# A change to a kernel

A Trainium2 kernel in raw Bass. Each change is traced through the code before it is run; then its result is given, and at the end why.

## The inputs

The reference program's inputs, by name, type and shape:

~~~text
L0_attn_x: float32 [2, 1024, 128]
L0_attn_ln_l_g: float32 [128]
L0_attn_ln_l_b: float32 [128]
L0_attn_ln_g_g: float32 [128]
L0_attn_ln_g_b: float32 [128]
L0_attn_wl_in: float32 [384, 128]
L0_attn_bl_in: float32 [384]
L0_attn_wl_out: float32 [128, 128]
L0_attn_bl_out: float32 [128]
L0_attn_wg_in: float32 [384, 128]
L0_attn_bg_in: float32 [384]
L0_attn_wg_out: float32 [128, 128]
L0_attn_bg_out: float32 [128]
L0_ffn_index_b: int32 [256]
L0_ffn_index_t: int32 [256]
L0_ffn_sw1: float32 [64, 128]
L0_ffn_sb1: float32 [64]
L0_ffn_sw2: float32 [64, 128]
L0_ffn_sb2: float32 [64]
L0_ffn_sw3: float32 [128, 64]
L0_ffn_sb3: float32 [128]
L0_ffn_s_ln_g: float32 [64]
L0_ffn_s_ln_b: float32 [64]
L0_ffn_sg_w: float32 [1, 128]
L0_ffn_sg_b: float32 [1]
L0_ffn_eg_w: float32 [8, 128]
L0_ffn_eg_b: float32 [8]
L0_ffn_exp_bias: float32 [8]
L0_ffn_ew1: float32 [8, 64, 128]
L0_ffn_eb1: float32 [8, 64]
L0_ffn_ew2: float32 [8, 64, 128]
L0_ffn_eb2: float32 [8, 64]
L0_ffn_ew3: float32 [8, 128, 64]
L0_ffn_eb3: float32 [8, 128]
L0_ffn_sel_ln_g: float32 [64]
L0_ffn_sel_ln_b: float32 [64]
L1_attn_w_q: float32 [16, 64, 128]
L1_attn_w_k: float32 [16, 64, 128]
L1_attn_w_v: float32 [16, 64, 128]
L1_attn_w_o: float32 [128, 1024]
L1_ffn_gate_w: float32 [128, 8]
L1_ffn_w1: float32 [8, 128, 512]
L1_ffn_b1: float32 [8, 512]
L1_ffn_w2: float32 [8, 512, 128]
L1_ffn_b2: float32 [8, 128]
L2_attn_ln_w: float32 [2, 128]
L2_attn_ln_b: float32 [2, 128]
L2_attn_Wk: float32 [2, 128, 128]
L2_attn_Wv: float32 [2, 128, 128]
L2_attn_Wr: float32 [2, 128, 128]
L2_attn_Wo: float32 [2, 128, 128]
L2_ffn_wg1: float32 [128, 32]
L2_ffn_bg1: float32 [32]
L2_ffn_wg2: float32 [32, 8]
L2_ffn_w_in: float32 [8, 128, 256]
L2_ffn_w_out: float32 [8, 256, 128]
L3_attn_Wq: float32 [16, 128, 8]
L3_attn_Wk: float32 [16, 128, 8]
L3_attn_Wv: float32 [16, 128, 8]
L3_attn_gn_weight: float32 [128]
L3_attn_gn_bias: float32 [128]
L3_attn_Wout: float32 [128, 128]
L3_ffn_Wg: float32 [128, 8]
L3_ffn_W1: float32 [8, 128, 256]
L3_ffn_b1: float32 [8, 256]
L3_ffn_W2: float32 [8, 256, 128]
L3_ffn_b2: float32 [8, 128]
~~~

## The kernel

This version passes the check below. Parts that the changes do not touch are left out, as marked.

~~~python
from contextlib import ExitStack
import concourse.bass as bass
from concourse import mybir
F32 = mybir.dt.float32
I32 = mybir.dt.int32
BF16 = mybir.dt.bfloat16
ALU = mybir.AluOpType
ACT = mybir.ActivationFunctionType
AX = mybir.AxisListType
P = 128
D = 128
B = 2
# ... lines 13 to 15 left out
GT = 4
# ... lines 17 to 22 left out
        self.eng, self.sem, self.base, self.k, self.turn, self.per = eng, sem, 0, 0, None, 0
# ... lines 24 to 26 left out
        at = self.base + self.k
# ... lines 28 to 61 left out
    def counted(self, name, total):
        if name not in self.shared:
            self.shared[name] = [self.sem(name), 0]
        sem, start = self.shared[name]
        self.shared[name][1] += total
        return Signal(sem, start)
# ... lines 68 to 72 left out
    at, out = 0, []
# ... lines 74 to 125 left out
        self.sem, self.start = sem, start
    def at(self, n):
        return self.start + n
# ... lines 129 to 202 left out
class Moe:
# ... lines 204 to 226 left out
    def finished(self):
        if self.sparse is None:
            return self.y_used.sem, self.y_used.at(NG * NE)
        return self.sparse.y_out.sem, self.sparse.y_out.at(self.sparse.BLOCKS)
# ... lines 231 to 408 left out
                tiles = slice(g0 * GT if r else 0, g1 * GT)
                act.wait_ge(s.gap.sem, s.gap.at(r + 1))
                act.activation(k.route[:, 5, tiles, :], k.route[:, 4, tiles, :], ACT.Exp).then_inc(s.ratio.sem, 1)
        if g and nxt is not None:
            if i == s.front_unit(g):
                front_out(act, k, nxt.norm, g - 1, **nxt.norm.affine)
            if isinstance(nxt, Moe) and nxt.gate == "gelu" and i == 4 * nf + 1:
                moe_glow_out(act, k, nxt, g - 1)
    if s.sparse is not None:
        sparse_scalar(act, k, s, s.sparse)
def moe_vector(dve, st, k, s):
    w, nf, S, nxt = s.w, s.nf, s.units, s.nxt
    dve.wait_ge(w.loaded, w.loads)
    if s.lead:
        moe_gates(dve, st, k, s, 0, 1)
    elif s.solo:
        front_stats(dve, st, k, 0, 1)
        front_rows(dve, k, s.norm, 0)
        front_stats(dve, st, k, 1, NG)
        for g in range(1, NG):
            front_rows(dve, k, s.norm, g)
        moe_top(dve, st, k, s, 0, 1, 0)
        moe_gates(dve, st, k, s, 0, 1)
    else:
        front_stats(dve, st, k, s.early, NG)
        for g in range(s.early, NG):
            front_rows(dve, k, s.norm, g)
        moe_top(dve, st, k, s, s.early, NG, s.early)
        if s.sparse is not None:
            sparse_masks(dve, st, k, s.sparse)
        moe_gates(dve, st, k, s)
    for g in range(s.groups):
        for e in range(NE):
            if s.sparse is not None and e == 1:
                sparse_places(dve, st, k, s.sparse)
            if s.sparse is not None and e == 2:
                sparse_lists(dve, st, k, s.sparse)
            if s.solo and g == 0 and e == NE - 1:
                moe_top(dve, st, k, s, 1, NG, 1)
            if s.lead and g == 0 and e in (2, 3):
                for late in ((1,), (2, 3))[e - 2]:
                    sparse_join(dve, st, k, s.prior, late)
            if s.lead and g == 0 and e == 4:
                front_stats(dve, st, k, 1, NG)
                for late in range(1, NG):
                    front_rows(dve, k, s.norm, late)
            if s.lead and g == 1 and e == 0:
                moe_top(dve, st, k, s, 1, NG, 1)
            if len(s.batches) > 1 and g == 1 and e == 0:
                moe_gates(dve, st, k, s, 1, NG, 1)
            if w.b2 is not None:
                if e:
                    dve.wait_ge(s.y_used.sem, s.y_used.at(g * NE + e))
                for j in range(GT):
                    t = g * GT + j
                    ins = dve.scalar_tensor_tensor(k.x[:, t, :], w.b2[:, e, :], k.comb[:, t, e:e + 1], k.x[:, t, :],
                                                   ALU.mult, ALU.add)
                st.done(ins)
            elif e:
                dve.wait_ge(s.y_used.sem, s.y_used.at(g * NE + e))
            dve.wait_ge(s.y_mm.sem, s.y_mm.at(g * S + (e + 1) * nf))
            for j in range(GT):
                t = g * GT + j
                ins = dve.scalar_tensor_tensor(k.x[:, t, :], k.ps[:, 2 + e % 4, j * P:(j + 1) * P],
                                               k.comb[:, t, e:e + 1], k.x[:, t, :], ALU.mult, ALU.add)
            ins.then_inc(s.y_used.sem, 1)
            if g and nxt is not None:
                late = 0 if s.lead and g == 1 else 0
                if e == late:
                    front_stats(dve, st, k, g - 1, g, nxt.norm.inner)
                if e == late + 1:
                    front_rows(dve, k, nxt.norm, g - 1, nxt.norm.inner, nxt.norm.plain)
                if e == 6 and isinstance(nxt, Moe):
                    moe_top(dve, st, k, nxt, g - 1, g, g - 1)
        dve.wait_ge(s.y_used.sem, s.y_used.at(g * NE + NE))
        st.done(token_stats(dve, k, g))
    if s.sparse is not None:
        sparse_vector(dve, st, k, s, s.sparse)
class Sparse:
    T0, TS = GT, NT - GT
# ... lines 489 to 495 stand in the diff
    ROWS, TURN, OUT, GLOW, GLOW_OUT, LOGITS, TOP = 22, 23, 24, 25, 26, 27, 28
    MASKS, EXPERTS, MARKS, PLACES, INDEX = 1, 2, (3, 6, 7), 5, 9
    PREFIX, LISTS = 1, 2
    def __init__(self, k, w):
        n, self.w = self.BLOCKS, w
        self.made = k.counted("sparse_made", 8)
# ... lines 502 to 508 stand in the diff
        self.xT_out = k.counted("xT_ready", self.PACKS)
        self.up_mm = k.counted("moe_hidden_mm", n)
        self.hidden = k.counted("moe_hidden", n)
        self.down_mm = k.counted("moe_y_mm", n)
        self.y_out = k.counted("moe_y_used", n)
        self.scattered = k.counted("sparse_scattered", 16 * n)
        self.added = k.counted("sparse_added", NG - 1)
        a = k.arena[:, k.moe_floats:]
        xg, xT, yb, ring, b1, self.gate, src, dst, experts = carve(
            a, (n * P,), (self.XRING * GW,), (n * P,), (self.RING, 2 * 4 * P), (self.RING * 4,), (n,), (n,), (n,), (n,))
        self.xg = xg.rearrange("p (b d) -> p b d", d=P)
        self.xT, self.ring = xT, ring
        self.yb = yb.rearrange("p (b d) -> p b d", d=P)
        self.b1 = b1.rearrange("p (r f) -> p r f", f=4)
        self.src, self.dst, self.experts = src.bitcast(I32), dst.bitcast(I32), experts.bitcast(I32)
        self.y_rows = [k.arena[:, at:at + self.TS * P].rearrange("p (t d) -> p t d", d=P) for at in self.BACK]
        C, E, scratch = self.CHOICES, NE, xg
        (marks, self.lane, self.below, self.ones, self.numbers, self.steps, self.own, self.spare, M, sel) = carve(
            yb, (C, P), (P,), (P,), (P,), (n,), (self.TS,), (C,), (n,), ((self.TS + 1) * E,), (C * E,))
        self.marks, self.M = marks, M.rearrange("p (t e) -> p t e", e=E)
        self.sel = sel.rearrange("p (c t e) -> p c t e", c=2, e=E)
        (self.rhs, hot, place, prod, more, pads, ahead, self.slot, slot_i, block_i, self.block, self.lane_of, self.gates,
         self.count, self.v, self.big, self.none) = carve(
            scratch, (C, 2 * n), (C, n), (self.TS * E,), (C * E,), (E, self.TS), (2, 2 * E), (n, E), (C,), (C,), (C,), (C,),
            (C,), (C,), (n,), (n,), (n,), (n,))
        self.hot, self.more, self.pads, self.ahead = hot, more, pads, ahead
        self.place = place.rearrange("p (t e) -> p t e", e=E)
        self.prod = prod.rearrange("p (c t e) -> p c t e", c=2, e=E)
        self.slot_i, self.block_i = slot_i.bitcast(I32), block_i.bitcast(I32)
    def pack(self, c):
        return min(GT, self.BLOCKS - c * GT)
def sparse_sync(sp, k, m, s):
    w, rows = s.w, s.w.x_rows[1:1 + s.TOKENS, :].rearrange("(t p) d -> p t d", p=P)
    sp.wait_ge(k.consts, 8)
    for g in range(1, NG):
        sp.wait_ge(m.norm.rows.sem, m.norm.rows.at(g + 1))
        if g == 1:
            sp.dma_start(w.x_rows[0:1, :], k.zeros[0:1, 0:2 * D].bitcast(F32)).then_inc(s.stored.sem, 16)
        sp.dma_start(rows[:, (g - 1) * GT:g * GT, :], k.xn[:, g * GT:(g + 1) * GT, :]).then_inc(s.stored.sem, 16)
    sp.wait_ge(s.listed.sem, s.listed.at(s.EXPERTS))
    for b in range(s.BLOCKS):
        r, filled = b % s.RING, s.filled[b % s.RING]
        e = sp.value_load(s.experts[0:1, b:b + 1], min_val=0, max_val=NE - 1)
        if b >= s.RING:
            sp.wait_ge(s.down_mm.sem, s.down_mm.at(b - s.RING + 1))
        sp.dma_start(s.ring[:, r, 0:4 * P], w.w1_in[:, bass.ds(e, 1), :].rearrange("p a f -> p (a f)"))\
            .then_inc(filled.sem, 16)
        sp.dma_start(s.ring[:, r, 4 * P:], w.w2_in[:, bass.ds(e, 1), :, :].rearrange("p a f d -> p (a f d)"))\
            .then_inc(filled.sem, 16)
        sp.dma_start(s.b1[:, r, :], w.b1_in[:, bass.ds(e, 1), :].rearrange("p a f -> p (a f)"))\
            .then_inc(filled.sem, 16)
    sp.wait_ge(s.scattered.sem, s.scattered.at(16 * s.BLOCKS))
    back = w.y_rows[1:1 + 2 * s.TOKENS, :].rearrange("(c t p) d -> c p t d", c=2, p=P)
    for g in range(NG - 1):
        tiles = slice(g * GT, (g + 1) * GT)
        for c in range(2):
            sp.dma_start(s.y_rows[c][:, tiles, :], back[c][:, tiles, :]).then_inc(s.y_in[g].sem, 16)
def sparse_pool(pool, k, m, s):
    def ramp(out, pattern, base, step):
        pool.iota(out, pattern=pattern, base=base, channel_multiplier=step, allow_small_or_imprecise_dtypes=True)\
            .then_inc(s.made.sem, 1)
    pool.wait_ge(m.norm.rows.sem, m.norm.rows.at(1))
    pool.memset(s.below, 1.0).then_inc(s.made.sem, 1)
    pool.memset(s.ones, 1.0).then_inc(s.made.sem, 1)
    pool.wait_ge(s.made.sem, s.made.at(2))
    pool.affine_select(out=s.below, in_=s.below, compare_op=ALU.is_ge, fill=0.0, base=-1, pattern=[[1, P]],
                       channel_multiplier=-1).then_inc(s.made.sem, 1)
    ramp(s.lane, [[1, P]], 0, 0)
    ramp(s.numbers, [[1, s.BLOCKS]], 0, 0)
    ramp(s.steps, [[P, s.TS]], 0, 0)
    ramp(s.own.rearrange("p (c t) -> p c t", c=2), [[s.TOKENS, 2], [P, s.TS]], 1, 1)
    ramp(s.spare, [[P, s.BLOCKS]], 1 + 2 * s.TOKENS, 1)
# ... lines 581 to 589 stand in the diff
            .then_inc(s.scattered.sem, 16)
def sparse_masks(dve, st, k, s):
    R = k.route[:, :, s.T0:, :]
    dve.wait_ge(s.made.sem, s.made.at(8))
    dve.memset(s.M[:, s.TS, :], 0.0)
    dve.memset(s.pads, 0.0)
    dve.tensor_copy(s.sel[:, 1], R[:, 2])
    dve.tensor_tensor(s.sel[:, 0], R[:, 1], R[:, 2], ALU.subtract)
    dve.tensor_copy(s.M[:, 0:s.TS, :], R[:, 1]).then_inc(s.listed.sem, 1)
    dve.wait_ge(s.listed.sem, s.listed.at(s.MASKS))
def sparse_prefix(pe, k, s):
    C = (s.TS + 1) * NE
    flat = s.M.rearrange("p t e -> p (t e)")
    pe.wait_ge(s.made.sem, s.made.at(8))
    pe.wait_ge(s.listed.sem, s.listed.at(s.MASKS))
    pe.matmul(k.ps[:, 7, 0:C], s.below, flat, start=True, stop=False, skip_group_check=True)
    for t in range(s.TS):
        ins = pe.matmul(k.ps[:, 7, (t + 1) * NE:C], s.ones, s.M[:, t, :].unsqueeze(1).broadcast_to([P, s.TS - t, NE]),
                        start=False, stop=(t == s.TS - 1), skip_group_check=True)
    ins.then_inc(s.listing.sem, 1)
def sparse_places(dve, st, k, s):
    n, C, TS = s.BLOCKS, s.CHOICES, s.TS
    dve.wait_ge(s.listing.sem, s.listing.at(s.PREFIX))
    before = k.ps[:, 7, 0:(TS + 1) * NE].rearrange("p (t e) -> p t e", e=NE)
    a, b = s.pads[:, 0, :], s.pads[:, 1, :]
    st.done(dve.tensor_tensor(s.more, before[:, TS, :].unsqueeze(2).broadcast_to([P, NE, TS]),
                              s.steps.unsqueeze(1).broadcast_to([P, NE, TS]), ALU.is_gt))
    st.done(dve.tensor_reduce(a[:, NE:], s.more, AX.X, ALU.add))
    st.done(dve.tensor_tensor(b[:, NE:], a[:, NE:], a[:, NE - 1:2 * NE - 1], ALU.add))
    st.done(dve.tensor_tensor(a[:, NE:], b[:, NE:], b[:, NE - 2:2 * NE - 2], ALU.add))
    st.done(dve.tensor_tensor(b[:, NE:], a[:, NE:], a[:, NE - 4:2 * NE - 4], ALU.add))
    dve.tensor_tensor(s.ahead, s.numbers.unsqueeze(2).broadcast_to([P, n, NE]),
                      b[:, NE:].unsqueeze(1).broadcast_to([P, n, NE]), ALU.is_ge)
    st.done(dve.scalar_tensor_tensor(s.place, b[:, NE - 1:2 * NE - 1].unsqueeze(1).broadcast_to([P, TS, NE]), float(P),
                                     before[:, 0:TS, :], ALU.mult, ALU.add))
    dve.tensor_reduce(s.count, s.ahead, AX.X, ALU.add)
    st.done(dve.tensor_tensor(s.prod, s.sel, s.place.unsqueeze(1).broadcast_to([P, 2, TS, NE]), ALU.mult))
    dve.tensor_scalar(s.experts, s.count, float(NE - 1), None, ALU.min).then_inc(s.listed.sem, 1)
    st.done(dve.tensor_reduce(s.slot, s.prod.rearrange("p c t e -> p (c t) e"), AX.X, ALU.add))
    dve.tensor_tensor(s.prod, s.sel, k.comb[:, s.T0:, :].unsqueeze(1).broadcast_to([P, 2, TS, NE]), ALU.mult)
    st.done(dve.tensor_copy(s.slot_i, s.slot))
    dve.tensor_reduce(s.gates, s.prod.rearrange("p c t e -> p (c t) e"), AX.X, ALU.add)
    st.done(dve.tensor_scalar(s.block_i, s.slot_i, 7, None, ALU.logical_shift_right))
    st.done(dve.tensor_copy(s.block, s.block_i))
    st.done(dve.scalar_tensor_tensor(s.lane_of, s.block, -float(P), s.slot, ALU.mult, ALU.add))
    for q in range(3):
        at = slice(q * C // 3, (q + 1) * C // 3)
        dve.tensor_tensor(s.marks[:, at, :], s.lane_of[:, at].unsqueeze(2).broadcast_to([P, C // 3, P]),
                          s.lane.unsqueeze(1).broadcast_to([P, C // 3, P]), ALU.is_equal).then_inc(s.listed.sem, 1)
        if q == 0:
            st.done(dve.tensor_tensor(s.hot, s.block.unsqueeze(2).broadcast_to([P, C, n]),
                                      s.numbers.unsqueeze(1).broadcast_to([P, C, n]), ALU.is_equal))
            dve.tensor_tensor(s.rhs[:, :, 0:n], s.hot, s.own.unsqueeze(2).broadcast_to([P, C, n]), ALU.mult)\
                .then_inc(s.listed.sem, 1)
            dve.tensor_tensor(s.rhs[:, :, n:], s.hot, s.gates.unsqueeze(2).broadcast_to([P, C, n]), ALU.mult)\
                .then_inc(s.listed.sem, 1)
def sparse_index(pe, k, s):
    C, n = s.CHOICES, s.BLOCKS
    for i in range(C):
        if i % (C // 3) == 0:
            pe.wait_ge(s.listed.sem, s.listed.at(max(s.MARKS[3 * i // C], s.PLACES)))
        ins = pe.matmul(k.ps[:, 7, P:P + 2 * n], s.marks[:, i, :], s.rhs[:, i, :], start=(i == 0), stop=(i == C - 1),
                        skip_group_check=True)
    ins.then_inc(s.listing.sem, 1)
def sparse_lists(dve, st, k, s):
    n = s.BLOCKS
    dve.wait_ge(s.listing.sem, s.listing.at(s.LISTS))
    dve.tensor_copy(s.gate, k.ps[:, 7, P + n:P + 2 * n])
    st.done(dve.tensor_copy(s.v, k.ps[:, 7, P:P + n]))
    dve.tensor_scalar(s.big, s.v, s.TOKENS + 0.5, -float(s.TOKENS), ALU.is_gt, ALU.mult)
    st.done(dve.tensor_scalar(s.none, s.v, 0.0, None, ALU.is_equal))
    st.done(dve.tensor_tensor(s.none, s.none, s.spare, ALU.mult))
    dve.tensor_tensor(s.src, s.v, s.big, ALU.add).then_inc(s.listed.sem, 1)
# ... lines 663 to 671 stand in the diff
            ins = pe.transpose(k.ps[:, 6 + c % 2, j * P:(j + 1) * P], s.xg[:, c * GT + j, :], k.ident[:, :])
        ins.then_inc(s.xT_ps.sem, 1)
    def up(b):
        filled = s.filled[b % s.RING]
        pe.wait_ge(s.xT_out.sem, s.xT_out.at(b // GT + 1))
        pe.wait_ge(filled.sem, filled.at(48 * (b // s.RING + 1)))
        if b < 2:
            pe.wait_ge(m.hidden.sem, m.hidden.at(m.units - 1 + b))
        else:
            pe.wait_ge(s.hidden.sem, s.hidden.at(b - 1))
        for f in range(4):
            ins = pe.matmul(k.ps[:, b % 2, f * P:(f + 1) * P], s.ring[:, b % s.RING, f * P:(f + 1) * P],
                            s.xT[:, b % (s.XRING * GT) * P:(b % (s.XRING * GT) + 1) * P], start=True, stop=True)
        ins.then_inc(s.up_mm.sem, 1)
    def down(b):
        pe.wait_ge(s.hidden.sem, s.hidden.at(b + 1))
        if b < 4:
            pe.wait_ge(m.y_used.sem, m.y_used.at(NE - 3 + b))
        else:
            pe.wait_ge(s.y_out.sem, s.y_out.at(b - 3))
        for f in range(4):
            ins = pe.matmul(k.ps[:, 2 + b % 4, 0:D], m.w.h[:, b % 2, f * P:(f + 1) * P],
                            s.ring[:, b % s.RING, (4 + f) * P:(5 + f) * P], start=(f == 0), stop=(f == 3))
        ins.then_inc(s.down_mm.sem, 1)
    pe.wait_ge(m.logits_out.sem, m.logits_out.at(1))
    pe.wait_ge(s.listed.sem, s.listed.at(s.INDEX))
    rows_in(0)
    rows_in(1)
    up(0)
    for b in range(s.BLOCKS):
        if b + 1 < s.BLOCKS:
            up(b + 1)
        if b % GT == 1 and b // GT + 2 < s.PACKS:
            rows_in(b // GT + 2)
        down(b)
        if b == s.TURN:
            pe.wait_ge(s.xT_out.sem, s.xT_out.at(s.PACKS))
            front_turn(pe, k, m.nxt.norm, 0)
        if isinstance(m.nxt, Moe) and b == s.GLOW:
            moe_glow(pe, k, m.nxt, 0)
        if isinstance(m.nxt, Moe) and b == s.LOGITS:
            moe_logits(pe, k, m.nxt, 0, 1)
    if isinstance(m.nxt, Causal):
        keep_busy(pe, k, 0, 72)
        front_turn(pe, k, m.nxt.norm, 1, 7)
def sparse_scalar(act, k, m, s):
    for b in range(s.BLOCKS):
        act.wait_ge(s.up_mm.sem, s.up_mm.at(b + 1))
        if b < 2:
            act.wait_ge(m.y_mm.sem, m.y_mm.at(m.units - 1 + b))
        else:
            act.wait_ge(s.down_mm.sem, s.down_mm.at(b - 1))
        for f in range(4):
            at = slice(f * P, (f + 1) * P)
            ins = act.activation(m.w.h[:, b % 2, at], k.ps[:, b % 2, at], m.func, bias=s.b1[:, b % s.RING, f:f + 1])
        ins.then_inc(s.hidden.sem, 1)
        if b == s.OUT:
            front_out(act, k, m.nxt.norm, 0, **m.nxt.norm.affine)
        if isinstance(m.nxt, Moe) and b == s.GLOW_OUT:
            moe_glow_out(act, k, m.nxt, 0)
    if isinstance(m.nxt, Causal):
        front_out(act, k, m.nxt.norm, 1, 7, **m.nxt.norm.affine)
def sparse_vector(dve, st, k, m, s):
    def turned(c):
        at = slice(c % s.XRING * GW, c % s.XRING * GW + s.pack(c) * P)
        dve.wait_ge(s.xT_ps.sem, s.xT_ps.at(c + 1))
        if c >= s.XRING:
            dve.wait_ge(s.up_mm.sem, s.up_mm.at((c - s.XRING + 1) * GT))
        dve.tensor_copy(s.xT[:, at], k.ps[:, 6 + c % 2, 0:s.pack(c) * P]).then_inc(s.xT_out.sem, 1)
    turned(0)
    turned(1)
    todo = [(e, t) for e in range(NE) for t in range(s.T0, NT)]
    for b in range(s.BLOCKS):
        if b % GT == 1 and b // GT + 2 < s.PACKS:
            turned(b // GT + 2)
        dve.wait_ge(s.down_mm.sem, s.down_mm.at(b + 1))
        dve.tensor_scalar(s.yb[:, b, :], k.ps[:, 2 + b % 4, 0:D], s.gate[:, b:b + 1], None, ALU.mult)\
            .then_inc(s.y_out.sem, 1)
        for e, t in todo[4 * b:4 * b + 4]:
            ins = dve.scalar_tensor_tensor(k.x[:, t, :], m.w.b2[:, e, :], k.comb[:, t, e:e + 1], k.x[:, t, :],
# ... lines 752 to 773 left out
class Causal:
    HEADS, DH = 16, 64
# ... lines 776 to 827 left out
        at = b * T + g * GW
# ... lines 829 to 858 left out
        for i, (_, kt, m, at) in enumerate(s.quads(u)):
# ... lines 860 to 1236 left out
        for at, rhs in ((bank + 2, w.wk), (bank + 3, w.wv)):
# ... lines 1238 to 1415 left out
class L0Moe:
# ... lines 1417 to 1420 left out
    def __init__(self, k, n, w, first):
# ... lines 1422 to 1425 left out
        self.gathered = [k.counted(f"gathered{m}", 16) for m in range(self.MT)]
# ... lines 1427 to 1460 left out
    def at(self, what):
        return self.order.index(what) + 1
# ... lines 1463 to 1514 left out
def l0moe_pool(pool, k, s):
# ... lines 1516 to 1522 left out
    for m in range(s.MT):
        pool.indirect_dma_start(s.xm[:, m, :], None, w.x_in if s.first else w.rows,
                                bass.IndirectOffsetOnAxis(ap=w.slot[:, m:m + 1], axis=0))\
            .then_inc(s.gathered[m].sem, 16)
# ... lines 1527 to 1655 left out
        at = slice(m * P, (m + 1) * P)
# ... lines 1657 to 1777 left out
def l0moe_vector(dve, st, k, s):
    w = s.w
    MT, R = s.MT, s.rt
    def slot_stats():
        for m in range(MT):
            dve.wait_ge(s.gathered[m].sem, s.gathered[m].at(16))
# ... lines 1784 to 1798 left out
        at = s.at(what)
# ... lines 1800 to 1892 left out
class Full:
    HEADS, DH = 16, 8
# ... lines 1895 to 1897 left out
    RING, SLOTS, PHASES = 3, 4, HEADS * B
# ... lines 1899 to 1963 left out
    def item(self, t, q, i, alone=False):
        at = (4 if not alone else 0) if i is None else i + (i >= 4 and q != -2)
        if t is None:
            number = at + (self.MAXIMA if q == -1 else 0)
            return number, number % self.RING, number - self.RING + 1
        place = self.STEP * q + at
        number = t * (self.STEP * self.SLOTS) + (self.MAXIMA + self.STEP + place)
        return number, place % self.RING, number - (1 if place < 2 else self.RING - 1)
# ... lines 1972 to 2483 left out
def build(nc, ins, out, plan):
    with ExitStack() as ctx:
# ... lines 2486 to 2491 left out
        L1w.y_rows = nc.dram_tensor("l1_y_rows", [1 + 2 * Sparse.TOKENS + Sparse.BLOCKS * P, D], F32, kind="Internal").ap()
# ... lines 2493 to 2521 left out
        F0.ib, F0.it, F0.ibc, F0.itc = (v.bitcast(I32) for v in (ib, it, ibc, itc))
# ... lines 2523 to 2526 left out
        F0.counted, F0.hot_made, F0.prepared = k.sem("l0_counted"), k.sem("l0_hot_made"), k.sem("l0_prepared")
# ... lines 2528 to 2810 left out
~~~

## The check

Each version is built for the chip and then run in the instruction-level simulator with its race detector on. The run must end, and the outputs must be finite and agree with the reference within bounds. A version can fail by a data race, a semaphore race, a deadlock, NaN or inf, wrong values, a read of memory that it has not written, or a refusal by the build. The simulator fills memory that was never written with NaN and refuses most reads of bytes that still belong to an earlier tile.

## Change 1, to the kernel above

~~~diff
--- before.py
+++ after.py
@@ -489,7 +489,7 @@
     TOKENS = TS * P
     CHOICES = 2 * TS
     BLOCKS = (2 * TOKENS + NE * (P - 1)) // P
-    RING, XRING = 6, 3
+    RING, XRING, FLIGHT = 6, 3, 2
     PACKS = (BLOCKS + GT - 1) // GT
     PREFIX_UNIT, INDEX_UNIT = 10, 18
     BACK = (8192, 12288)
@@ -502,7 +502,7 @@
         self.listed = k.counted("sparse_listed", 9)
         self.listing = k.counted("sparse_listing", 2)
         self.stored = k.counted("rows_stored", 16 * NG)
-        self.gathered = [k.counted(f"gathered{c}", 16 * min(2 * GT, n - 2 * GT * c)) for c in range(self.PACKS // 2)]
+        self.gathered = [k.counted(f"gathered{c}", 16 * len(range(c, n, GT))) for c in range(GT)]
         self.filled = [k.counted(f"sparse_in{r}", 48 * len(range(r, n, self.RING))) for r in range(self.RING)]
         self.y_in = [k.counted(f"sparse_in{g}", 32) for g in range(NG - 1)]
         self.xT_ps = k.counted("turned", self.PACKS)
@@ -581,9 +581,12 @@
     pool.wait_ge(s.stored.sem, s.stored.at(16 * NG))
     pool.wait_ge(s.listed.sem, s.listed.at(s.INDEX))
     for b in range(s.BLOCKS):
+        if b >= s.FLIGHT:
+            landed = s.gathered[(b - s.FLIGHT) % GT]
+            pool.wait_ge(landed.sem, landed.at(16 * ((b - s.FLIGHT) // GT + 1)))
         pool.indirect_dma_start(s.xg[:, b, :], None, s.w.x_rows,
                                 bass.IndirectOffsetOnAxis(ap=s.src[:, b:b + 1], axis=0))\
-            .then_inc(s.gathered[b // (2 * GT)].sem, 16)
+            .then_inc(s.gathered[b % GT].sem, 16)
     for b in range(s.BLOCKS):
         pool.wait_ge(s.y_out.sem, s.y_out.at(b + 1))
         pool.indirect_dma_start(s.w.y_rows, bass.IndirectOffsetOnAxis(ap=s.dst[:, b:b + 1], axis=0), s.yb[:, b, :], None)\
@@ -663,9 +666,8 @@
     dve.tensor_tensor(s.dst, s.v, s.none, ALU.add).then_inc(s.listed.sem, 1)
 def sparse_tensor(pe, k, m, s):
     def rows_in(c):
-        if c % 2 == 0:
-            come = s.gathered[c // 2]
-            pe.wait_ge(come.sem, come.at(16 * min(2 * GT, s.BLOCKS - c * GT)))
+        for come in s.gathered[:s.pack(c)]:
+            pe.wait_ge(come.sem, come.at(16 * (c + 1)))
         if c >= 2:
             pe.wait_ge(s.xT_out.sem, s.xT_out.at(c - 1))
         for j in range(s.pack(c)):
~~~

### Trace

1. The hunks, in order.
 - Class constants: `RING, XRING, FLIGHT = 6, 3, 2` adds a name; RING and XRING keep their values.
 - Constructor: `s.gathered` becomes a list of GT semaphores, each sized by `len(range(c, n, GT))`. The names remain `gathered{c}`.
 - `sparse_pool`: a wait before each gather from block 2 on, and the increment moves to `gathered[b % GT]`. Buffer `s.xg` and index list `s.src` are addressed as before.
 - `rows_in`: one wait per two packs becomes one wait per block of the pack. Banks 6 and 7 and the `xT_out` wait are untouched.

2. Sizes. `GT = 4` is printed; NE and NT are not. The scan in `sparse_places` shifts by 1, 2 and 4 over NE columns, which fits NE = 8. `late in ((1,), (2, 3))[e - 2]` names groups 1 to 3, which fits NG = 4, NT = 16 and TS = 12. Then CHOICES = 24, and BLOCKS = (2·1536 + 8·127)//128 = 4088//128 = 31. PACKS = 34//4 = 8. The constant TOP = 28 lies inside 31, and `C // 3` = 8 is whole, so the inference is consistent with the printed code.

3. First hunk. The tuple has three names and three values. `s.FLIGHT` is read in `sparse_pool`, where s is the Sparse object, and GT is a module constant. No name is missing.

4. Constructor totals. Before: 16·min(8, 31 − 8c) for c = 0..3 gives 128, 128, 128, 112. After: residues 0, 1 and 2 each hold 8 blocks (last ones 28, 29, 30), and residue 3 holds 7 (last 27). That gives 128, 128, 128, 112 again. Question: can the shared counter behind `counted` drift for other users, such as `L0Moe`, which takes `gathered{m}` with 16 each? `self.shared[name][1] += total` receives the same amount for the same four names, so every `start` stays the same. The actual increments must match too: block b posts 16 on `gathered[b % GT]`, giving 8, 8, 8 and 7 gathers, exactly the reserved totals.

5. Pool loop by hand, values relative to start.
 - b = 0: no wait; gather into `xg[:, 0, :]`, semaphore 0.
 - b = 1: no wait; semaphore 1.
 - b = 2: landed = gathered[0], at 16·(0//4 + 1) = 16; waits for block 0.
 - b = 5: index 3%4 = 3, at 16; block 3.
 - b = 6: index 4%4 = 0, at 32; block 4, the second on semaphore 0.
 - b = 17: index 15%4 = 3, at 16·(15//4 + 1) = 64; block 15, the fourth on semaphore 3.
 - b = 30: index 28%4 = 0, at 16·8 = 128; block 28, the eighth.
 Every wait names a gather already issued two trips earlier, so none needs an increment that lies further down the Pool queue.

6. Question: can a wait for 16·n be met by a mixture of increments from two DMAs? The Trainium skill's DMA page warns that two in-flight DMAs on one semaphore can fill each other's count, because the engines complete independently, and that only the full 16 means all data landed. Users of one semaphore are b − 4 and b. Before gather b is issued, the wait at trip b − 2 has required block b − 4 complete. Example: semaphore 0 receives block 4 only after trip 2 saw it at 16; it receives block 8 only after trip 6 saw 32. At most one gather is outstanding per semaphore, so an intermediate value such as 32 can come only from blocks 0 and 4 in full. The two gathers in flight, b − 1 and b, use different residues. The warning is met by the `landed` wait.

7. The earlier owners of these semaphores: could the first gather's increment meet an old wait? The first touch still follows `pool.wait_ge(s.stored.sem, ...)` and `pool.wait_ge(s.listed.sem, s.listed.at(s.INDEX))`. What was ordered before either wait is ordered before all four semaphores' first increments, then as now. The L0Moe waits are partly left out; its printed gather posts 16 on `gathered[m]` and its stats wait at 16. Which object is built first is not shown, but neither its start nor its total is altered.

8. The reader, `rows_in(c)`. `s.gathered[:s.pack(c)]` is all four for c = 0..6. Transpose j reads `xg[:, c * GT + j, :]`; block 4c + j has residue j and is number c + 1 on that semaphore, so 16·(c + 1) is exact.
 - c = 0: four semaphores at 16, blocks 0 to 3.
 - c = 1: at 32, blocks 4 to 7. The old code relied on c = 0 for these; the new code waits for them itself.
 - c = 4: at 80, blocks 16 to 19.
 - c = 7: pack = min(4, 31 − 28) = 3, semaphores 0 to 2 at 128, blocks 28 to 30.
 Suspicion: would semaphore 3 be asked for 128 with only 112 available? The slice of three excludes it, and its 112 is consumed at c = 6 as 16·7. It closes.

9. Memory under the gathers. `xg` is also the scratch for `rhs`, `v`, `none` and the rest. Question: can an early gather overwrite scratch still in use? The gathers follow `listed.at(INDEX)` = 9, whose ninth increment is attached to the last DVE reader of `s.v` and `s.none`. That DVE work itself follows `listing.at(LISTS)`, carried by the last PE matmul reading `s.rhs`. The added waits only delay writes, and each block has its own 128 columns, so no slot is recycled.

10. Deadlock through the delay. Pool now stays longer in the gather loop before the scatters. Each gather needs `s.src`, `w.x_rows` (stored by SP before its expert loop) and an earlier gather's completion; none needs PE, ScalarE or DVE progress past `listed`. PE at `rows_in(2)` is reached after `down(0)`, `up(2)` at b = 1, and waits at 48 for blocks 8 to 11, which Pool supplies unaided. The scatters start once gather 30 is issued; their waits on `y_out` are for DVE work that does not wait for any scatter. `yb` has a column block per b, so DVE is not held either. No cycle forms.

11. Tail. Pool itself waits up to block 28. Blocks 29 and 30 are awaited by PE at `rows_in(7)`, and `y_out.at(31)`, which Pool waits for before its last scatter, comes after them through the transposes, `up`, `down` and the DVE multiply. A later reuse of `gathered1` or `gathered2` by Pool is therefore ordered after the final increments. Any other reader of `s.gathered` would be in left-out lines; none is printed.

12. Weighing. The riskiest new access is the PE read of `xg` under intermediate counts on a semaphore used by successive DMAs. It is closed by `pool.wait_ge(landed.sem, landed.at(16 * ((b - s.FLIGHT) // GT + 1)))`, which allows one outstanding gather per semaphore because FLIGHT = 2 is below GT = 4. Totals, per-block counts and the short last pack all agree. The forecast is that the version passes, with slower gathers as the visible effect.

Verdict before the run: it passes the check (chance of passing: 95 in 100).

### Result

The version passed the check. It also gave the right result on a Trainium2 chip.

## Why change 1 passed

A near version failed with a semaphore race:

~~~text
SemaphoreRace: Pool (I-2000) waits for semaphore $122 gathered0 >= 48, which can be met by Pool (I-1994) (incremented it to 48) and also by Pool (I-1997) (incremented it to 64): on hardware the wait may pass after either.
~~~

From that version to this one:

~~~diff
--- before.py
+++ after.py
@@ -503,5 +503,5 @@
         self.listing = k.counted("sparse_listing", 2)
         self.stored = k.counted("rows_stored", 16 * NG)
-        self.gathered = [k.counted(f"gathered{c}", 16 * min(2 * GT, n - 2 * GT * c)) for c in range(self.PACKS // 2)]
+        self.gathered = [k.counted(f"gathered{c}", 16 * len(range(c, n, GT))) for c in range(GT)]
         self.filled = [k.counted(f"sparse_in{r}", 48 * len(range(r, n, self.RING))) for r in range(self.RING)]
         self.y_in = [k.counted(f"sparse_in{g}", 32) for g in range(NG - 1)]
@@ -583,9 +583,9 @@
     for b in range(s.BLOCKS):
         if b >= s.FLIGHT:
-            landed = b - s.FLIGHT
-            pool.wait_ge(s.gathered[landed // (2 * GT)].sem, s.gathered[landed // (2 * GT)].at(16 * (landed % (2 * GT) + 1)))
+            landed = s.gathered[(b - s.FLIGHT) % GT]
+            pool.wait_ge(landed.sem, landed.at(16 * ((b - s.FLIGHT) // GT + 1)))
         pool.indirect_dma_start(s.xg[:, b, :], None, s.w.x_rows,
                                 bass.IndirectOffsetOnAxis(ap=s.src[:, b:b + 1], axis=0))\
-            .then_inc(s.gathered[b // (2 * GT)].sem, 16)
+            .then_inc(s.gathered[b % GT].sem, 16)
     for b in range(s.BLOCKS):
         pool.wait_ge(s.y_out.sem, s.y_out.at(b + 1))
@@ -667,7 +667,6 @@
 def sparse_tensor(pe, k, m, s):
     def rows_in(c):
-        if c % 2 == 0:
-            come = s.gathered[c // 2]
-            pe.wait_ge(come.sem, come.at(16 * min(2 * GT, s.BLOCKS - c * GT)))
+        for come in s.gathered[:s.pack(c)]:
+            pe.wait_ge(come.sem, come.at(16 * (c + 1)))
         if c >= 2:
             pe.wait_ge(s.xT_out.sem, s.xT_out.at(c - 1))
~~~

The easiest place to break was the new Pool wait inside the gather loop. A wait on a partial count of DMA increments is sound only if every increment it does not count is ordered after the wait or after the increments it counts. Here `.then_inc(s.gathered[b % GT].sem, 16)` puts neighbouring blocks on different semaphores. The wait `landed.at(16 * ((b - s.FLIGHT) // GT + 1))` proves block b − 4 landed, two trips before gather b is issued on that semaphore. FLIGHT = 2 is below GT = 4, so each semaphore has at most one gather outstanding.

The near version kept `s.gathered[b // (2 * GT)]`, so blocks 0 to 7 shared `gathered0`, and waited at `16 * (landed % (2 * GT) + 1)`. With two gathers in flight, the increments of a block and its successor were both pending at the wait. The message shows this: the wait for `gathered0 >= 48` "can be met by Pool (I-1994) (incremented it to 48) and also by Pool (I-1997) (incremented it to 64)". Which blocks these are depends on the semaphore's start, which is not printed because `L0Moe` counts on the same name: blocks 0 and 1 if it is 32. They are a block and its successor.

The rule comes from the message and from the Trainium skill's DMA page: DMAs in flight on one semaphore can fill each other's count, so where a wait counts only some of them and nothing orders them, each in-flight slot needs its own. `rows_in` follows the new split by waiting for every block of its pack at `16 * (c + 1)`.

The trace in hindsight. The forecast was right. Step 6 decided it: block b − 4 is complete before block b reuses its semaphore. Recounted: totals 128, 128, 128, 112; trip 17 waits for block 15 at 64 on semaphore 3; trip 30 waits for block 28 at 128; the last pack has three blocks.

Step 2 inferred NE = 8, NG = 4 and NT = 16, whose definitions are left out; the 31 blocks rest on that. Steps 7 and 11 rested partly on left-out lines about the other users of the `gathered` names. The pass settles those doubts for the simulator, and the right result on the chip is evidence for that run there.

To carry over. When a change adds a wait on one DMA out of a stream, count how many DMAs can be outstanding on that semaphore at the wait. With a partial count of DMA increments, each increment not counted must be ordered after the wait or after the counted ones. Where the wait is on one DMA alone and nothing orders the DMAs in flight, as here, there must be only one on that semaphore, so spread the stream over more semaphores than the in-flight depth, or at least as many, and recount every reader's threshold, the short last pack included.
